# Second pass: output ring of four with a store semaphore per slot, and a new instruction order on the Scalar and Vector engines

A Trainium2 kernel in raw Bass, reviewed for correctness before it was run.

## The reference

~~~python
import numpy as np
import jax
import jax.numpy as jnp
def _softmax(x, axis=-1):
    return jax.nn.softmax(x, axis=axis)
def _gelu(x):
    return jax.nn.gelu(x, approximate=True)
def _silu(x):
    return jax.nn.silu(x)
def _sigmoid(x):
    return jax.nn.sigmoid(x)
def _layernorm(x, axis=-1, eps=1e-05):
    m = jnp.mean(x, axis=axis, keepdims=True)
    v = jnp.var(x, axis=axis, keepdims=True)
    return (x - m) / jnp.sqrt(v + eps)
def _scatter_add(tgt, idx, src, axis=0):
    return tgt.at[idx].add(src)
def _segment_sum(src, seg, n):
    return jax.ops.segment_sum(src, seg, n)
kernel_name = 'mk_seq_postln_d1_jaxref_r4_4725c7'
def setup_inputs(seed: int=0):
    np.random.seed(seed)
    _w = jnp.asarray
    def _L0_attn_setup():
        import jax, jax.numpy as jnp
        import numpy as np
        B, S, D, H = (4, 512, 256, 16)
        DH = D // H
        EPS = 1e-06
        def _phi(t):
            return jax.nn.elu(t) + 1.0
        key = jax.random.key(seed)
        ks = jax.random.split(key, 5)
        scale = 1.0 / np.sqrt(D)
        return {'x': jax.random.normal(ks[0], (B, S, D), dtype=jnp.float32), 'Wq': jax.random.normal(ks[1], (D, D), dtype=jnp.float32) * scale, 'Wk': jax.random.normal(ks[2], (D, D), dtype=jnp.float32) * scale, 'Wv': jax.random.normal(ks[3], (D, D), dtype=jnp.float32) * scale, 'Wo': jax.random.normal(ks[4], (D, D), dtype=jnp.float32) * scale}
    _L0_attn_in = _L0_attn_setup()
    def _L0_ffn_setup():
        import jax, jax.numpy as jnp
        import numpy as np
        EPS = 1e-05
        key = jax.random.key(seed)
        kx, kw, kb = jax.random.split(key, 3)
        B, S, K, N = (8, 2048, 256, 256)
        x = jax.random.normal(kx, (B, S, K), dtype=jnp.float32)
        W = jax.random.normal(kw, (N, K), dtype=jnp.float32) * 0.02
        weight_scale = jnp.maximum(jnp.max(jnp.abs(W), axis=1, keepdims=True) / 127.0, EPS)
        weight_int8 = jnp.clip(jnp.round(W / weight_scale), -128, 127).astype(jnp.int8)
        bias = jax.random.normal(kb, (N,), dtype=jnp.float32) * 0.01
        return {'x': x, 'weight_int8': weight_int8, 'weight_scale': weight_scale, 'bias': bias}
    _L0_ffn_in = _L0_ffn_setup()
    _d = {'L0_attn_x': _L0_attn_in['x'], 'L0_attn_Wq': _L0_attn_in['Wq'], 'L0_attn_Wk': _L0_attn_in['Wk'], 'L0_attn_Wv': _L0_attn_in['Wv'], 'L0_attn_Wo': _L0_attn_in['Wo'], 'L0_ffn_weight_int8': _L0_ffn_in['weight_int8'], 'L0_ffn_weight_scale': _L0_ffn_in['weight_scale'], 'L0_ffn_bias': _L0_ffn_in['bias']}
    _x0 = _d['L0_attn_x']
    _d['L0_attn_x'] = jax.random.normal(jax.random.fold_in(jax.random.key(seed), 1), (1, 4096, 256), dtype=_x0.dtype)
    del _x0
    return _d
def reference(L0_attn_x, L0_attn_Wq, L0_attn_Wk, L0_attn_Wv, L0_attn_Wo, L0_ffn_weight_int8, L0_ffn_weight_scale, L0_ffn_bias):
    def _L0_attn_ref(x, Wq, Wk, Wv, Wo):
        import jax, jax.numpy as jnp
        import numpy as np
        B, S, D, H = (4, 512, 256, 16)
        DH = D // H
        EPS = 1e-06
        def _phi(t):
            return jax.nn.elu(t) + 1.0
        b, s, d = x.shape
        q = _phi((x @ Wq).reshape(b, s, H, DH))
        k = _phi((x @ Wk).reshape(b, s, H, DH))
        v = (x @ Wv).reshape(b, s, H, DH)
        qT = jnp.moveaxis(q, 1, 0)
        kT = jnp.moveaxis(k, 1, 0)
        vT = jnp.moveaxis(v, 1, 0)
        S0 = jnp.zeros((b, H, DH, DH), dtype=x.dtype)
        z0 = jnp.zeros((b, H, DH), dtype=x.dtype)
        def step(carry, qkv):
            Smat, z = carry
            qt, kt, vt = qkv
            Smat = Smat + kt[..., :, None] * vt[..., None, :]
            z = z + kt
            num = jnp.einsum('bhd,bhde->bhe', qt, Smat)
            den = jnp.einsum('bhd,bhd->bh', qt, z)
            out = num / (den[..., None] + EPS)
            return ((Smat, z), out)
        _, outs = jax.lax.scan(step, (S0, z0), (qT, kT, vT))
        out = jnp.moveaxis(outs, 0, 1).reshape(b, s, d)
        return out @ Wo
    def _L0_ffn_ref(x, weight_int8, weight_scale, bias):
        import jax, jax.numpy as jnp
        import numpy as np
        EPS = 1e-05
        B, S, K = x.shape
        x2 = x.reshape(-1, K)
        x_scale = jnp.maximum(jnp.abs(x2).max() / 127.0, EPS)
        x_int8 = jnp.clip(jnp.round(x2 / x_scale), -128, 127).astype(jnp.int8)
        acc_i32 = jax.lax.dot_general(x_int8, weight_int8.T, dimension_numbers=(((1,), (0,)), ((), ())), preferred_element_type=jnp.int32)
        out = acc_i32.astype(jnp.float32) * x_scale * weight_scale.T
        out = out + bias
        return out.reshape(B, S, -1)
    x = L0_attn_x
    x = _layernorm(x + _L0_attn_ref(x, L0_attn_Wq, L0_attn_Wk, L0_attn_Wv, L0_attn_Wo), axis=-1)
    x = _layernorm(x + _L0_ffn_ref(x, L0_ffn_weight_int8, L0_ffn_weight_scale, L0_ffn_bias), axis=-1)
    return x
_drawn_inputs = setup_inputs
def setup_inputs(seed=0):
    import zlib
    import numpy as np
    out = dict(_drawn_inputs(seed))
    spreads = {}
    factors = {'L0_attn_Wq': 6.543, 'L0_attn_Wk': 3.508, 'L0_ffn_bias': 5.853}
    for name, (base, spread) in spreads.items():
        noise = np.random.default_rng([zlib.crc32(name.encode()), seed]).standard_normal(out[name].shape)
        drawn = base * np.exp(spread * noise) if base else spread * noise
        out[name] = jnp.asarray(drawn.astype(out[name].dtype))
    for name, factor in factors.items():
        out[name] = (out[name] * factor).astype(out[name].dtype)
    return out
~~~

## The kernel before

This version passed the check below.

~~~python
import concourse.bass as bass
from concourse import mybir
from contextlib import ExitStack
def linear_attention_int8_ffn_kernel(nc, x, xT, wq, wk, wv, wo, w8T, w_scale, bias, out):
    fp32, fp32r, bf16, int8 = (mybir.dt.float32, mybir.dt.float32r, mybir.dt.bfloat16, mybir.dt.int8)
    ALU = mybir.AluOpType
    ACT = mybir.ActivationFunctionType
    AX = mybir.AxisListType
    P = 128
    S, D = x.shape
    T = S // P
    DK = D // P
    DH = 16
    H = D // DH
    PAIRS = H // 2
    PR = 2 * DH
    PAD = 3 * DH
    RING = 4
    BANKS = 4
    LN_EPS, DEN_EPS, SCALE_FLOOR = 1e-5, 1e-6, 1e-5
    MAGIC = 1.5 * 2.0 ** 23
    G = T // 2
    with ExitStack() as ctx:
        def sb(name, shape, dt=fp32):
            return ctx.enter_context(nc.sbuf_tensor(name, shape, dt))
        def pb(name):
            return ctx.enter_context(nc.psum_tensor(name, [P, 512], fp32))
        def sem(name):
            return ctx.enter_context(nc.semaphore(name))
        X = sb("X", [P, T * D])
        xt = [sb(f"xt{i}", [P, DK, P]) for i in range(2)]
        W = sb("W", [P, DK, 4 * D])
        Whi = sb("Whi", [P, DK, 4 * D], fp32r)
        Wlo = sb("Wlo", [P, DK, 4 * D], fp32r)
        W8 = sb("W8", [P, DK, D // 4], mybir.dt.int32)
        Wb = sb("Wb", [P, DK, D], bf16)
        wscale = sb("wscale", [P, D])
        biasr = sb("biasr", [P, D])
        tri = sb("tri", [P, P])
        anti = sb("anti", [P, P])
        ident = sb("ident", [P, P])
        block_mask = sb("block_mask", [P, P])
        tri_r = sb("tri_r", [P, P], fp32r)
        anti_r = sb("anti_r", [P, P], fp32r)
        eps_col = sb("eps_col", [P, 1])
        magic_col = sb("magic_col", [P, 2])
        xhi = [sb(f"xhi{i}", [P, DK, P], fp32r) for i in range(2)]
        xlo = [sb(f"xlo{i}", [P, DK, P], fp32r) for i in range(2)]
        neg = [sb(f"neg{i}", [P, 2 * D]) for i in range(2)]
        ex = [sb(f"ex{i}", [P, 2 * D]) for i in range(2)]
        phi = [sb(f"phi{i}", [P, 2 * D]) for i in range(2)]
        khl = [sb(f"khl{i}", [P, 2, D], fp32r) for i in range(2)]
        vpad = [sb(f"vpad{i}", [P, PAIRS, PAD]) for i in range(RING)]
        qn = [sb(f"qn{i}", [P, D]) for i in range(2)]
        qz = sb("qz", [P, D])
        den = sb("den", [P, H])
        den_eps = sb("den_eps", [P, H])
        rden = sb("rden", [P, H])
        parity = sb("parity", [P, 2])
        kT = [sb(f"kT{i}", [P, 2, DK, P], fp32r) for i in range(2)]
        qThi = [sb(f"qThi{i}", [P, DK, 2, P], fp32r) for i in range(2)]
        qTlo = [sb(f"qTlo{i}", [P, DK, 2, P], fp32r) for i in range(2)]
        qT = [sb(f"qT{i}", [P, DK, P]) for i in range(RING)]
        state = [sb(f"state{i}", [P, DK, P]) for i in range(RING)]
        A = [sb(f"A{i}", [P, BANKS, 4, P]) for i in range(2)]
        oThi = sb("oThi", [P, DK, P], fp32r)
        oTlo = sb("oTlo", [P, DK, P], fp32r)
        xa = [sb(f"xa{i}", [P, D]) for i in range(2)]
        stats = sb("stats", [P, 6])
        mean_var = [sb(f"mean_var{i}", [P, 2]) for i in range(2)]
        var1 = sb("var1", [P, T])
        absmax = sb("absmax", [P, T])
        std1 = sb("std1", [P, T])
        rstd1 = sb("rstd1", [P, T])
        rowmax = sb("rowmax", [P, T])
        gmax = sb("gmax", [P, 1])
        gmax_all = sb("gmax_all", [P, 1])
        xs = sb("xs", [P, 1])
        inv_xs = sb("inv_xs", [P, 1])
        wxs = sb("wxs", [P, D])
        rinv = sb("rinv", [P, T])
        xv = [sb(f"xv{i}", [P, 2 * D]) for i in range(2)]
        xm = [sb(f"xm{i}", [P, 2 * D]) for i in range(2)]
        xi = [sb(f"xi{i}", [P, 2 * DK, P], bf16) for i in range(2)]
        ff = [sb(f"ff{i}", [P, 2 * D]) for i in range(2)]
        ffx = [sb(f"ffx{i}", [P, 2 * D]) for i in range(2)]
        r2 = [sb(f"r2{i}", [P, 2 * D]) for i in range(RING)]
        stats2 = sb("stats2", [P, 2, 6])
        mv2 = [sb(f"mv2{i}", [P, 2, 2]) for i in range(2)]
        std2 = [sb(f"std2{i}", [P, 2]) for i in range(2)]
        rstd2 = [sb(f"rstd2{i}", [P, 2]) for i in range(2)]
        shift2 = [sb(f"shift2{i}", [P, 2]) for i in range(2)]
        res = [sb(f"res{i}", [P, 2 * D]) for i in range(2)]
        QK = pb("QK")
        VP = pb("VP")
        ZS = pb("ZS")
        TA = pb("TA")
        TB = pb("TB")
        SC = [pb("SC0"), pb("SC1")]
        OY = pb("OY")
        xt_in = [sem("xt_in0"), sem("xt_in1")]
        x_in = [sem("x_in0"), sem("x_in1")]
        w_in = [sem(f"w_in{i}") for i in range(4)]
        ffn_in = sem("ffn_in")
        ones_set = sem("ones_set")
        consts = sem("consts")
        pads_zero = sem("pads_zero")
        w_hi_act = sem("w_hi_act")
        w_hi_dve = sem("w_hi_dve")
        w_lo = sem("w_lo")
        tri_ready = sem("tri_ready")
        x_hi = sem("x_hi")
        x_lo = sem("x_lo")
        qk_done = sem("qk_done")
        v_done = sem("v_done")
        exp_done = sem("exp_done")
        neg_done = sem("neg_done")
        phi_done = sem("phi_done")
        k_hi = sem("k_hi")
        k_lo = sem("k_lo")
        v_ready = sem("v_ready")
        z_done = sem("z_done")
        qz_done = sem("qz_done")
        den_done = sem("den_done")
        den_eps_done = sem("den_eps_done")
        rden_done = sem("rden_done")
        qn_ready = sem("qn_ready")
        kt_done = sem("kt_done")
        kt_hi = sem("kt_hi")
        kt_lo = sem("kt_lo")
        qt_done = sem("qt_done")
        qt_hi = sem("qt_hi")
        qt_lo = sem("qt_lo")
        qt_ready = sem("qt_ready")
        kv_done = sem("kv_done")
        state_ready = sem("state_ready")
        qs_done = sem("qs_done")
        score_done = sem("score_done")
        masked_dve = sem("masked_dve")
        copied_act = sem("copied_act")
        masked_pool = sem("masked_pool")
        av_done = sem("av_done")
        ot_hi = sem("ot_hi")
        ot_lo = sem("ot_lo")
        y_done = sem("y_done")
        xa_done = sem("xa_done")
        stats_done = sem("stats_done")
        mean_done = sem("mean_done")
        centred = sem("centred")
        absmax_done = sem("absmax_done")
        var_kept = sem("var_kept")
        wb_ready = sem("wb_ready")
        std1_done = sem("std1_done")
        rstd1_done = sem("rstd1_done")
        rowmax_done = sem("rowmax_done")
        gmax_done = sem("gmax_done")
        gall_done = sem("gall_done")
        xs_done = sem("xs_done")
        inv_done = sem("inv_done")
        wxs_done = sem("wxs_done")
        rinv_done = sem("rinv_done")
        xv_done = sem("xv_done")
        shift2_done = sem("shift2_done")
        clipped_dve = sem("clipped_dve")
        clipped_pool = sem("clipped_pool")
        xit_done = sem("xit_done")
        xi_ready = sem("xi_ready")
        ffn_done = sem("ffn_done")
        ff_done = sem("ff_done")
        ffx_done = sem("ffx_done")
        r2_done = sem("r2_done")
        stats2_done = sem("stats2_done")
        mv2_done = sem("mv2_done")
        std2_done = sem("std2_done")
        rstd2_done = sem("rstd2_done")
        res_done = sem("res_done")
        stored = [sem("stored0"), sem("stored1")]
        def wait(eng, s, v):
            if not isinstance(v, int) or v > 0:
                eng.wait_ge(s, v)
        def live(t, n=T):
            return not isinstance(t, int) or 0 <= t < n
        def early(n):
            return isinstance(n, int) and 1 <= n <= 2
        def ending(n):
            return isinstance(n, int) and n == T + 1
        def walk(eng, step, first, last, total, unroll):
            for n in range(first):
                step(n, n % unroll)
            with eng.Fori(first, last - unroll + 1, unroll) as n:
                for r in range(unroll):
                    step(n + r, r)
            for n in range(last, total):
                step(n, n % unroll)
        ON_ACT = (1,)
        ON_DVE = tuple(j for j in range(BANKS) if j not in ON_ACT)
        def taken(t, j):
            on, s = (ON_ACT, copied_act) if j in ON_ACT else (ON_DVE, masked_dve)
            return s, len(on) * t + on.index(j) + 1
        STEPS1 = T + 4
        STEPS2 = G + 6
        def pass1(eng, step, last=T):
            walk(eng, step, RING, last, STEPS1, RING)
        def pass2(eng, step):
            walk(eng, step, 2 * RING, G, STEPS2, RING)
        def tile_of(buf, t, n=1):
            return buf[:, bass.ds(t * D, n * D)]
        def pairs16(buf, first, n):
            v = buf[:, first:first + n, :].rearrange("p a (c e) -> p a c e", e=DH)
            return v[:, :, 0:PAD // DH:2, :]
        block = ctx.enter_context(nc.Block())
        @block.sync
        def _(sp):
            def load(n, b):
                if live(n):
                    wait(sp, x_lo, n - 1)
                    sp.dma_start(xt[b][:, :, :], xT[:, bass.ds(n * P, P)].rearrange("(k p) s -> p k s", p=P)).then_inc(xt_in[b], 16)
                    wait(sp, x_in[b], (n - b) * 8)
                    sp.dma_start(tile_of(X, n), x[bass.ds(n * P, P), :]).then_inc(x_in[b], 16)
            def load_w(i, w):
                sp.dma_start(W[:, :, i * D:(i + 1) * D], w.rearrange("(k p) n -> p k n", p=P)).then_inc(w_in[i], 16)
            def load_first(n):
                sp.dma_start(xt[n][:, :, :], xT[:, n * P:(n + 1) * P].rearrange("(k p) s -> p k s", p=P)).then_inc(xt_in[n], 16)
            load_first(0)
            load_w(0, wq)
            load_w(1, wk)
            load_w(2, wv)
            load_first(1)
            load_w(3, wo)
            for n in range(2):
                sp.dma_start(tile_of(X, n), x[n * P:(n + 1) * P, :]).then_inc(x_in[n], 16)
            sp.dma_start(W8[:, :, :], w8T.rearrange("(k p) n -> p k n", p=P)).then_inc(ffn_in, 16)
            sp.dma_start(wscale[:, :], w_scale).then_inc(ffn_in, 16)
            sp.dma_start(biasr[:, :], bias).then_inc(ffn_in, 16)
            with sp.Fori(2, T - 1, 2) as n:
                for b in range(2):
                    load(n + b, b)
            def store(g, r):
                h = g - 6
                if live(h, G):
                    c = r % 2
                    wait(sp, res_done, 2 * h + 2)
                    sp.dma_start(out[bass.ds(h * 2 * P, 2 * P), :].rearrange("(t p) d -> p t d", p=P),
                                 res[c][:, :].rearrange("p (t d) -> p t d", d=D)).then_inc(stored[c], 16)
            pass2(sp, store)
            for b in range(2):
                sp.wait_ge(stored[b], 16 * (G // 2))
        @block.gpsimd
        def _(pool):
            pool.wait_ge(ones_set, 4)
            pool.affine_select(out=tri[:, :], in_=tri[:, :], compare_op=ALU.is_ge, fill=0.0, base=0,
                               pattern=[[1, P]], channel_multiplier=-1).then_inc(consts, 1)
            pool.affine_select(out=anti[:, :], in_=anti[:, :], compare_op=ALU.is_gt, fill=0.0, base=0,
                               pattern=[[-1, P]], channel_multiplier=1).then_inc(consts, 1)
            pool.affine_select(out=ident[:, :], in_=ident[:, :], compare_op=ALU.is_equal, fill=0.0, base=0,
                               pattern=[[1, P]], channel_multiplier=-1).then_inc(consts, 1)
            bm = block_mask[:, :].rearrange("p (a e) -> p a e", e=DH)
            pool.affine_select(out=bm, in_=bm, compare_op=ALU.is_ge, fill=0.0, base=0,
                               pattern=[[-DH, P // DH], [0, DH]], channel_multiplier=1).then_inc(consts, 1)
            pool.wait_ge(consts, 4)
            pool.affine_select(out=bm, in_=bm, compare_op=ALU.is_ge, fill=0.0, base=DH - 1,
                               pattern=[[DH, P // DH], [0, DH]], channel_multiplier=-1).then_inc(consts, 1)
            def step(n, r):
                split_x(n + 1, (r + 1) % 2)
                b = r % 2
                t = n - 2
                if live(t):
                    for i, j in enumerate(ON_ACT):
                        wait(pool, copied_act, len(ON_ACT) * t + i + 1)
                        a = A[b][:, j, :, :]
                        pool.tensor_tensor(a, a, tri[:, :].unsqueeze(1).broadcast_to([P, 4, P]),
                                           ALU.mult).then_inc(masked_pool, 1)
            def split_x(n, b):
                if live(n):
                    wait(pool, x_hi, n + 1)
                    wait(pool, v_done, n - 1)
                    pool.tensor_tensor(xlo[b][:, :, :], xt[b][:, :, :], xhi[b][:, :, :].bitcast(fp32),
                                       ALU.subtract).then_inc(x_lo, 1)
            split_x(0, 0)
            pass1(pool, step, T - RING)
            pool.wait_ge(gmax_done, 1)
            pool.partition_all_reduce(gmax_all[:, :], gmax[:, :], P, bass.bass_isa.ReduceOp.max).then_inc(gall_done, 1)
            def group(g, r):
                if live(g, G):
                    wait(pool, xv_done, 2 * g + 2)
                    wait(pool, xit_done, g - 1)
                h = g - 4
                if live(h, G):
                    wait(pool, res_done, 2 * (h - RING + 1))
                    wait(pool, ffx_done, 2 * h + 2)
                    pool.tensor_tensor(r2[r][:, :].rearrange("p (t d) -> p t d", d=D),
                                       ffx[r % 2][:, :].rearrange("p (t d) -> p t d", d=D),
                                       biasr[:, :].unsqueeze(1).broadcast_to([P, 2, D]), ALU.add).then_inc(r2_done, 1)
                if live(g, G):
                    pool.tensor_scalar(xm[r % 2][:, D:2 * D], xv[r % 2][:, D:2 * D], MAGIC + 127.0, MAGIC - 128.0,
                                       ALU.min, ALU.max).then_inc(clipped_pool, 1)
            pass2(pool, group)
        @block.scalar
        def _(act):
            def k_transposed(n, r, b):
                t = n - 1
                if live(t):
                    wait(act, kt_done, t + 1)
                    wait(act, score_done, BANKS * (t - 1))
                    act.activation(kT[1 - b][:, 0, :, :].rearrange("p k s -> p (k s)"), TA[:, 0:D],
                                   ACT.Copy).then_inc(kt_hi, 1)
            def copy_scores(n, r, b):
                t = n - 2
                if live(t):
                    for j in ON_ACT:
                        wait(act, score_done, BANKS * t + j + 1)
                        wait(act, av_done, t - 1)
                        act.activation(A[b][:, j, :, :].rearrange("p h t -> p (h t)"), SC[j % 2][:, :],
                                       ACT.Copy).then_inc(copied_act, 1)
            def exponential(n, r, b):
                if live(n):
                    wait(act, qk_done, n + 1)
                    act.activation(neg[b][:, :], QK[:, :], ACT.Relu, scale=-1.0).then_inc(neg_done, 1)
                    wait(act, neg_done, n + 1)
                    wait(act, phi_done, n - 1)
                    act.activation(ex[b][:, :], neg[b][:, :], ACT.Exp, scale=-1.0).then_inc(exp_done, 1)
            def k_and_v(n, r, b):
                if live(n):
                    wait(act, phi_done, n + 1)
                    wait(act, z_done, 2 * (n - 1))
                    act.activation(khl[b][:, 0, :], phi[b][:, D:2 * D], ACT.Copy).then_inc(k_hi, 1)
                if live(n):
                    wait(act, v_done, n + 1)
                    wait(act, av_done, n - RING + 1)
                    act.activation(pairs16(vpad[r], 0, PAIRS),
                                   VP[:, 0:D].rearrange("p (a c e) -> p a c e", c=2, e=DH),
                                   ACT.Copy).then_inc(v_ready, 1)
            def q_transposed(n, r, b):
                t = n - 1
                if live(t):
                    wait(act, qt_done, t + 1)
                    wait(act, qs_done, t - RING + 1)
                    wait(act, score_done, BANKS * (t - 1))
                    src = TB[:, 0:D].rearrange("p (k t) -> p k t", k=DK)
                    act.activation(qT[(r - 1) % RING][:, :, :], src, ACT.Copy).then_inc(qt_ready, 1)
                    for odd in range(2):
                        act.activation(qThi[1 - b][:, :, odd, :], src, ACT.Copy,
                                       scale=parity[:, odd:odd + 1]).then_inc(qt_hi, 1)
            def split_next(n, r, b):
                split_x(n + 1, 1 - b)
            def step(n, r):
                b = r % 2
                t = n - 3
                if live(t):
                    wait(act, av_done, t + 1)
                    wait(act, y_done, t)
                    act.activation(oThi[:, :, :].rearrange("p k t -> p (k t)"), OY[:, 0:D],
                                   ACT.Copy).then_inc(ot_hi, 1)
                parts = [k_transposed, split_next, copy_scores, exponential, k_and_v, q_transposed]
                if early(n):
                    parts = [split_next, k_transposed, exponential, copy_scores, q_transposed, k_and_v]
                if early(n) and n == 2:
                    parts[1:3] = exponential, k_transposed
                for part in parts:
                    part(n, r, b)
            def split_x(n, b):
                if live(n):
                    wait(act, xt_in[b], (n - b) * 8 + 16)
                    wait(act, v_done, n - 1)
                    act.activation(xhi[b][:, :, :], xt[b][:, :, :], ACT.Copy).then_inc(x_hi, 1)
            split_x(0, 0)
            for i in (0, 2, 3):
                act.wait_ge(w_in[i], 16)
                act.activation(Whi[:, :, i * D:(i + 1) * D], W[:, :, i * D:(i + 1) * D], ACT.Copy).then_inc(w_hi_act, 1)
            act.wait_ge(pads_zero, RING + 1)
            act.wait_ge(tri_ready, 3)
            pass1(act, step, T - RING)
            act.wait_ge(var_kept, T)
            act.activation(std1[:, :], var1[:, :], ACT.Sqrt, bias=eps_col[:, 0:1]).then_inc(std1_done, 1)
            def group(g, r):
                b = r % 2
                if live(g, G):
                    wait(act, clipped_dve, g - 1)
                    wait(act, clipped_pool, g - 1)
                    for i in range(2):
                        act.activation(xv[b][:, i * D:(i + 1) * D], tile_of(X, 2 * g + i), ACT.Identity,
                                       bias=magic_col[:, 0:1], scale=rinv[:, bass.ds(2 * g + i, 1)]).then_inc(xv_done, 1)
                h = g - 2
                if live(h, G):
                    wait(act, xit_done, h + 1)
                    wait(act, ffn_done, h - 1)
                    act.activation(xi[b][:, :, :].rearrange("p k t -> p (k t)"), [TA, TB][b][:, :], ACT.Identity,
                                   bias=magic_col[:, 1:2]).then_inc(xi_ready, 1)
                h = g - 5
                if live(h, G):
                    c = 1 - b
                    wait(act, mv2_done, 2 * h + 2)
                    act.activation(std2[c][:, :], mv2[c][:, :, 1], ACT.Sqrt, bias=eps_col[:, 0:1]).then_inc(std2_done, 1)
                h = g - 6
                if live(h, G):
                    wait(act, shift2_done, h + 1)
                    wait(act, stored[b], (h - b) * 8)
                    for i in range(2):
                        act.activation(res[b][:, i * D:(i + 1) * D], r2[(r - 6) % RING][:, i * D:(i + 1) * D],
                                       ACT.Identity, bias=shift2[b][:, i:i + 1],
                                       scale=rstd2[b][:, i:i + 1]).then_inc(res_done, 1)
            act.wait_ge(rinv_done, 1)
            pass2(act, group)
        @block.vector
        def _(dve):
            for buf in (tri, anti, ident, block_mask):
                dve.memset(buf[:, :], 1.0).then_inc(ones_set, 1)
            for buf in vpad + [state[0]]:
                dve.memset(buf[:, :, :], 0.0).then_inc(pads_zero, 1)
            dve.memset(eps_col[:, :], LN_EPS).then_inc(ones_set, 1)
            for i, v in enumerate((MAGIC, -MAGIC)):
                dve.memset(magic_col[:, i:i + 1], v).then_inc(ones_set, 1)
            dve.wait_ge(consts, 5)
            dve.tensor_copy(tri_r[:, :], tri[:, :]).then_inc(tri_ready, 1)
            dve.tensor_copy(anti_r[:, :], anti[:, :]).then_inc(tri_ready, 1)
            dve.tensor_reduce(parity[:, :], block_mask[:, :].rearrange("p (a c e) -> p c a e", c=2, e=DH)[:, :, :, 0],
                              AX.X, ALU.add).then_inc(tri_ready, 1)
            dve.wait_ge(w_in[1], 16)
            dve.tensor_copy(Whi[:, :, D:2 * D], W[:, :, D:2 * D]).then_inc(w_hi_dve, 1)
            for i in range(4):
                cols = slice(i * D, (i + 1) * D)
                dve.wait_ge(*((w_hi_dve, 1) if i == 1 else (w_hi_act, (1, 0, 2, 3)[i])))
                dve.tensor_tensor(Wlo[:, :, cols], W[:, :, cols], Whi[:, :, cols].bitcast(fp32),
                                  ALU.subtract).then_inc(w_lo, 1)
            dve.wait_ge(ffn_in, 48)
            dve.tensor_copy(Wb[:, :, :], W8[:, :, :].bitcast(int8)).then_inc(wb_ready, 1)
            dve.wait_ge(pads_zero, RING + 1)
            dve.wait_ge(ones_set, 7)
            dve.wait_ge(tri_ready, 3)
            def mask(t, b, k):
                if k in ON_ACT:
                    return
                wait(dve, score_done, BANKS * t + k + 1)
                wait(dve, av_done, t - 1)
                dve.tensor_tensor(A[b][:, k, :, :], SC[k % 2][:, :].rearrange("p (h t) -> p h t", t=P),
                                  tri[:, :].unsqueeze(1).broadcast_to([P, 4, P]),
                                  ALU.mult).then_inc(masked_dve, 1)
            def k_low(n, r, b, c):
                if live(n):
                    wait(dve, k_hi, n + 1)
                    dve.tensor_tensor(khl[b][:, 1, :], phi[b][:, D:2 * D], khl[b][:, 0, :].bitcast(fp32),
                                      ALU.subtract).then_inc(k_lo, 1)
            def q_low(n, r, b, c):
                if live(n - 1):
                    for odd in range(2):
                        wait(dve, qt_hi, 2 * (n - 1) + odd + 1)
                        dve.scalar_tensor_tensor(out=qTlo[c][:, :, odd, :], in0=qT[(r - 1) % RING][:, :, :],
                                                 scalar=parity[:, odd:odd + 1],
                                                 in1=qThi[c][:, :, odd, :].bitcast(fp32),
                                                 op0=ALU.mult, op1=ALU.subtract).then_inc(qt_lo, 1)
            def centre(n, b):
                t = n - 4
                if live(t):
                    wait(dve, mean_done, t + 1)
                    dve.tensor_scalar(var1[:, bass.ds(t, 1)], mean_var[b][:, 1:2], 0.0, None,
                                      ALU.max).then_inc(var_kept, 1)
                    dve.tensor_scalar(tile_of(X, t), xa[b][:, :], mean_var[b][:, 0:1], None,
                                      ALU.subtract).then_inc(centred, 1)
            def greatest(n, b):
                t = n - 4
                if live(t):
                    wait(dve, centred, t + 1)
                    dve.tensor_reduce(absmax[:, bass.ds(t, 1)], tile_of(X, t), AX.X, ALU.max,
                                      apply_absolute_value=True).then_inc(absmax_done, 1)
            def step(n, r):
                b, c = r % 2, (r + 1) % 2
                t = n - 2
                if live(t) and live(t + 1):
                    wait(dve, kv_done, t + 1)
                    wait(dve, qs_done, t + 2 - RING)
                    dve.tensor_tensor(state[(r - 1) % RING][:, :, :], ZS[:, D:2 * D].rearrange("p (k e) -> p k e", e=P),
                                      block_mask[:, :].unsqueeze(1).broadcast_to([P, DK, P]),
                                      ALU.mult).then_inc(state_ready, 1)
                if live(n - 4):
                    wait(dve, xa_done, n - 3)
                    dve.bn_stats(stats[:, :], xa[b][:, :]).then_inc(stats_done, 1)
                    wait(dve, stats_done, n - 3)
                if live(n - 3):
                    wait(dve, ot_hi, n - 2)
                    dve.tensor_tensor(oTlo[:, :, :].rearrange("p k t -> p (k t)"), OY[:, 0:D],
                                      oThi[:, :, :].rearrange("p k t -> p (k t)").bitcast(fp32),
                                      ALU.subtract).then_inc(ot_lo, 1)
                if live(n - 4):
                    dve.bn_aggr(mean_var[b][:, :], stats[:, :]).then_inc(mean_done, 1)
                if live(n - 2):
                    mask(n - 2, b, 0)
                if live(n - 1):
                    wait(dve, z_done, 2 * n - 1)
                    dve.tensor_tensor(qz[:, :], ZS[:, 0:D], phi[c][:, 0:D], ALU.mult).then_inc(qz_done, 1)
                if not ending(n):
                    centre(n, b)
                if live(n - 1):
                    wait(dve, qz_done, n)
                    dve.tensor_reduce(den[:, :], qz[:, :].rearrange("p (h e) -> p h e", e=DH), AX.X,
                                      ALU.add).then_inc(den_done, 1)
                if live(n - 1):
                    wait(dve, kt_hi, n)
                    dve.tensor_tensor(kT[c][:, 1, :, :].rearrange("p k s -> p (k s)"), TA[:, 0:D],
                                      kT[c][:, 0, :, :].rearrange("p k s -> p (k s)").bitcast(fp32),
                                      ALU.subtract).then_inc(kt_lo, 1)
                if live(n - 1):
                    wait(dve, den_done, n)
                    dve.tensor_scalar(den_eps[:, :], den[:, :], DEN_EPS, None, ALU.add).then_inc(den_eps_done, 1)
                if live(n - 2):
                    mask(n - 2, b, 1)
                if live(n - 1):
                    wait(dve, den_eps_done, n)
                    dve.reciprocal(rden[:, :], den_eps[:, :]).then_inc(rden_done, 1)
                if not ending(n):
                    greatest(n, b)
                if live(n - 1):
                    wait(dve, rden_done, n)
                    wait(dve, qt_done, n - 2)
                    dve.tensor_tensor(qn[c][:, :].rearrange("p (h e) -> p h e", e=DH),
                                      phi[c][:, 0:D].rearrange("p (h e) -> p h e", e=DH),
                                      rden[:, :].unsqueeze(2).broadcast_to([P, H, DH]),
                                      ALU.mult).then_inc(qn_ready, 1)
                if live(n):
                    wait(dve, exp_done, n + 1)
                    wait(dve, kv_done, n - 1)
                    dve.scalar_tensor_tensor(out=phi[b][:, :], in0=QK[:, :], scalar=1.0, in1=ex[b][:, :],
                                             op0=ALU.add, op1=ALU.max).then_inc(phi_done, 1)
                if live(n - 2):
                    mask(n - 2, b, 2)
                t = n - 3
                if live(t):
                    wait(dve, y_done, t + 1)
                    wait(dve, x_in[c], (t - c) * 8 + 16)
                    dve.tensor_tensor(xa[c][:, :], OY[:, D:2 * D], tile_of(X, t), ALU.add).then_inc(xa_done, 1)
                if live(n - 2):
                    mask(n - 2, b, 3)
                if ending(n):
                    centre(n, b)
                    greatest(n, b)
                for part in ((q_low, k_low) if early(n) else (k_low, q_low)):
                    part(n, r, b, c)
            pass1(dve, step)
            dve.wait_ge(std1_done, 1)
            dve.reciprocal(rstd1[:, :], std1[:, :]).then_inc(rstd1_done, 1)
            dve.wait_ge(rstd1_done, 1)
            dve.wait_ge(absmax_done, T)
            dve.tensor_tensor(rowmax[:, :], absmax[:, :], rstd1[:, :], ALU.mult).then_inc(rowmax_done, 1)
            dve.wait_ge(rowmax_done, 1)
            dve.tensor_reduce(gmax[:, :], rowmax[:, :], AX.X, ALU.max).then_inc(gmax_done, 1)
            dve.wait_ge(gall_done, 1)
            dve.tensor_scalar(xs[:, :], gmax_all[:, :], 1.0 / 127.0, SCALE_FLOOR, ALU.mult, ALU.max).then_inc(xs_done, 1)
            dve.wait_ge(xs_done, 1)
            dve.reciprocal(inv_xs[:, :], xs[:, :]).then_inc(inv_done, 1)
            dve.wait_ge(inv_done, 1)
            dve.tensor_scalar(rinv[:, :], rstd1[:, :], inv_xs[:, 0:1], None, ALU.mult).then_inc(rinv_done, 1)
            dve.tensor_scalar(wxs[:, :], wscale[:, :], xs[:, 0:1], None, ALU.mult).then_inc(wxs_done, 1)
            dve.wait_ge(rinv_done, 1)
            dve.wait_ge(wxs_done, 1)
            def group(g, r):
                b = r % 2
                c = 1 - b
                h = g - 3
                if live(h, G):
                    wait(dve, ffn_done, h + 1)
                    dve.tensor_tensor(ff[c][:, :].rearrange("p (t d) -> p t d", d=D),
                                      SC[c][:, :].rearrange("p (t d) -> p t d", d=D),
                                      wxs[:, :].unsqueeze(1).broadcast_to([P, 2, D]),
                                      ALU.mult).then_inc(ff_done, 1)
                    wait(dve, ff_done, h + 1)
                    wait(dve, r2_done, h - 1)
                h = g - 5
                if live(h, G):
                    wait(dve, std2_done, h + 1)
                    dve.reciprocal(rstd2[c][:, :], std2[c][:, :]).then_inc(rstd2_done, 1)
                h = g - 3
                if live(h, G):
                    for i in range(2):
                        dve.scalar_tensor_tensor(out=ffx[c][:, i * D:(i + 1) * D], in0=tile_of(X, 2 * h + i),
                                                 scalar=rstd1[:, bass.ds(2 * h + i, 1)], in1=ff[c][:, i * D:(i + 1) * D],
                                                 op0=ALU.mult, op1=ALU.add).then_inc(ffx_done, 1)
                if live(g, G):
                    wait(dve, xv_done, 2 * g + 1)
                    wait(dve, xit_done, g - 1)
                    dve.tensor_scalar(xm[b][:, 0:D], xv[b][:, 0:D], MAGIC + 127.0, MAGIC - 128.0,
                                      ALU.min, ALU.max).then_inc(clipped_dve, 1)
                h = g - 4
                if live(h, G):
                    wait(dve, r2_done, h + 1)
                    for i in range(2):
                        dve.bn_stats(stats2[:, i, :], r2[r][:, i * D:(i + 1) * D]).then_inc(stats2_done, 1)
                    wait(dve, stats2_done, 2 * h + 2)
                h = g - 5
                if live(h, G):
                    wait(dve, rstd2_done, h + 1)
                    dve.scalar_tensor_tensor(out=shift2[c][:, :], in0=mv2[c][:, :, 0], scalar=-1.0, in1=rstd2[c][:, :],
                                             op0=ALU.mult, op1=ALU.mult).then_inc(shift2_done, 1)
                h = g - 4
                if live(h, G):
                    for i in range(2):
                        dve.bn_aggr(mv2[b][:, i, :], stats2[:, i, :]).then_inc(mv2_done, 1)
            pass2(dve, group)
        @block.tensor
        def _(pe):
            def project(b, bank, width, first, lo_parts=None):
                for i, (xs_, w) in enumerate(((xhi, Whi), (xlo, Whi), (xhi, Wlo))):
                    if i == 2 and lo_parts:
                        pe.wait_ge(w_lo, lo_parts)
                    for k in range(DK):
                        mm = pe.matmul(bank[:, 0:width], xs_[b][:, k, :], w[:, k, first:first + width],
                                       start=(i == 0 and k == 0), stop=(i == 2 and k == DK - 1))
                return mm
            def scores(t, b, j):
                before = taken(t, j - 2) if j >= 2 else taken(t - 1, j + 2)
                wait(pe, *before)
                r = PR * j
                for k in range(DK):
                    for i, (side, q) in enumerate(((0, qThi), (0, qTlo), (1, qThi))):
                        mm = pe.matmul(SC[j % 2][:, k * D:(k + 1) * D], kT[b][r:r + PR, side, k, :],
                                       q[b][r:r + PR, k, :, :].rearrange("p e t -> p (e t)"),
                                       start=(k == 0 and i == 0), stop=(i == 2), skip_group_check=True)
                mm.then_inc(score_done, 1)
            def values(t, b, r):
                wait(pe, masked_dve, len(ON_DVE) * (t + 1))
                wait(pe, masked_pool, len(ON_ACT) * (t + 1))
                for k in range(DK):
                    for odd in range(2):
                        for j in range(BANKS):
                            mm = pe.matmul(OY[PR * j:PR * (j + 1), k * P:(k + 1) * P],
                                           vpad[r][:, 4 * k + j, odd * DH:odd * DH + PR],
                                           A[b][:, j, 2 * k + odd, :], start=False, stop=True,
                                           tile_position=(0, PR * j), skip_group_check=True)
                mm.then_inc(av_done, 1)
            def project_qk(n, b):
                if live(n):
                    wait(pe, x_lo, n + 1)
                    wait(pe, phi_done, n)
                    first = isinstance(n, int) and n == 0
                    project(b, QK, 2 * D, 0, 2 if first else None).then_inc(qk_done, 1)
            def project_out(n):
                t = n - 3
                if live(t):
                    if isinstance(t, int) and t == 0:
                        pe.wait_ge(w_lo, 4)
                    wait(pe, ot_lo, t + 1)
                    for i, (o, w) in enumerate(((oThi, Whi), (oThi, Wlo), (oTlo, Whi))):
                        for k in range(DK):
                            mm = pe.matmul(OY[:, D:2 * D], o[:, k, :], w[:, k, 3 * D:4 * D],
                                           start=(i == 0 and k == 0), stop=(i == 2 and k == DK - 1),
                                           skip_group_check=True)
                    mm.then_inc(y_done, 1)
            def step(n, r):
                b, c = r % 2, (r + 1) % 2
                if early(n):
                    project_qk(n, b)
                t = n - 3
                if live(t):
                    wait(pe, qt_ready, t + 1)
                    wait(pe, state_ready, t)
                    wait(pe, xa_done, t)
                    for k in range(DK):
                        mm = pe.matmul(OY[:, k * P:(k + 1) * P], state[(r - 3) % RING][:, k, :],
                                       qT[(r - 3) % RING][:, k, :], start=(k == 0), stop=True,
                                       skip_group_check=True)
                    mm.then_inc(qs_done, 1)
                    values(t, c, (r - 3) % RING)
                t = n - 2
                if live(t):
                    wait(pe, qt_lo, 2 * (t + 1))
                    wait(pe, kt_lo, t + 1)
                    scores(t, b, 0)
                t = n - 1
                if live(t):
                    wait(pe, k_lo, t + 1)
                    wait(pe, state_ready, t)
                    for i in range(2):
                        mm = pe.matmul(ZS[:, 0:D], tri_r[:, :], khl[c][:, i, :],
                                       start=(isinstance(t, int) and t == 0 and i == 0), stop=True,
                                       skip_group_check=True)
                    mm.then_inc(z_done, 1)
                    wait(pe, kt_lo, t)
                    for k in range(DK):
                        mm = pe.transpose(TA[:, k * P:(k + 1) * P], phi[c][:, D + k * P:D + (k + 1) * P], ident[:, :])
                    mm.then_inc(kt_done, 1)
                if live(n - 2):
                    scores(n - 2, b, 1)
                if not early(n):
                    project_qk(n, b)
                if ending(n):
                    project_out(n)
                if live(n - 2):
                    scores(n - 2, b, 2)
                if live(n):
                    start = isinstance(n, int) and n == 0
                    wait(pe, v_ready, n)
                    if start:
                        pe.wait_ge(w_hi_act, 2)
                    project(b, VP, D, 2 * D, 3 if start else None).then_inc(v_done, 1)
                if not ending(n):
                    project_out(n)
                t = n - 1
                if live(t):
                    wait(pe, qn_ready, t + 1)
                    wait(pe, qt_hi, 2 * t)
                    for k in range(DK):
                        mm = pe.transpose(TB[:, k * P:(k + 1) * P], qn[c][:, k * P:(k + 1) * P], ident[:, :])
                    mm.then_inc(qt_done, 1)
                if live(n - 2):
                    scores(n - 2, b, 3)
                t = n - 1
                if live(t):
                    wait(pe, qz_done, t + 1)
                    for i in range(2):
                        mm = pe.matmul(ZS[:, 0:D], anti_r[:, :], khl[c][:, i, :], start=False, stop=True,
                                       skip_group_check=True)
                    mm.then_inc(z_done, 1)
                    wait(pe, v_ready, t + 1)
                    for k in range(DK):
                        mm = pe.matmul(ZS[:, D + k * P:D + (k + 1) * P], phi[c][:, D + k * P:D + (k + 1) * P],
                                       pairs16(vpad[(r - 1) % RING], 4 * k, 4), start=False, stop=True,
                                       skip_group_check=True)
                    mm.then_inc(kv_done, 1)
            pe.wait_ge(pads_zero, RING + 1)
            pe.wait_ge(w_hi_act, 1)
            pe.wait_ge(w_hi_dve, 1)
            pe.wait_ge(tri_ready, 2)
            pass1(pe, step)
            def group(g, r):
                b = r % 2
                c = 1 - b
                h = g - 1
                if live(h, G):
                    wait(pe, clipped_dve, h + 1)
                    wait(pe, clipped_pool, h + 1)
                    wait(pe, xi_ready, h - 1)
                    for j in range(2 * DK):
                        mm = pe.transpose([TA, TB][c][:, j * P:(j + 1) * P], xm[c][:, j * P:(j + 1) * P], ident[:, :])
                    mm.then_inc(xit_done, 1)
                h = g - 2
                if live(h, G):
                    wait(pe, xi_ready, h + 1)
                    wait(pe, ff_done, h - 1)
                    for i in range(2):
                        for k in range(DK):
                            mm = pe.matmul(SC[b][:, i * D:(i + 1) * D], xi[b][:, i * DK + k, :], Wb[:, k, :],
                                           start=(i == 0 and k == 0), stop=(k == DK - 1), skip_group_check=True)
                    mm.then_inc(ffn_done, 1)
            pe.wait_ge(wb_ready, 1)
            pass2(pe, group)
def kernel(L0_attn_x, L0_attn_Wq, L0_attn_Wk, L0_attn_Wv, L0_attn_Wo,
           L0_ffn_weight_int8, L0_ffn_weight_scale, L0_ffn_bias):
    import numpy as np
    import concourse.bacc as bacc
    from concourse import mybir
    from concourse.bass_utils import run_bass_kernel_spmd
    x = np.ascontiguousarray(L0_attn_x)
    batch, s, d = x.shape
    x = x.reshape(batch * s, d)
    arrays = {
        "x": x,
        "xT": np.ascontiguousarray(x.T),
        "wq": np.ascontiguousarray(L0_attn_Wq),
        "wk": np.ascontiguousarray(L0_attn_Wk),
        "wv": np.ascontiguousarray(L0_attn_Wv),
        "wo": np.ascontiguousarray(L0_attn_Wo),
        "w8T": np.ascontiguousarray(np.asarray(L0_ffn_weight_int8).T).view(np.int32),
        "w_scale": np.ascontiguousarray(np.broadcast_to(np.asarray(L0_ffn_weight_scale).reshape(1, d), (128, d))),
        "bias": np.ascontiguousarray(np.broadcast_to(np.asarray(L0_ffn_bias).reshape(1, d), (128, d))),
    }
    nc = bacc.Bacc("TRN2", target_bir_lowering=False, num_devices=1)
    args = [nc.dram_tensor(f"in_{k}", a.shape, mybir.dt.from_np(a.dtype), kind="ExternalInput").ap()
            for k, a in arrays.items()]
    out = nc.dram_tensor("out", (batch * s, d), mybir.dt.float32, kind="ExternalOutput").ap()
    linear_attention_int8_ffn_kernel(nc, *args, out)
    r = run_bass_kernel_spmd(nc, [{f"in_{k}": a for k, a in arrays.items()}], core_ids=[0])
    return r.results[0]["out"].reshape(batch, s, d)
~~~

## The change

The second pass (int8 feed-forward, residual, second layernorm) should stall less. The result buffer `res` grows from two slots to four, each with its own `stored` semaphore, so ScalarE need not wait on a recent store. On ScalarE the small square root of the second layernorm moves to the head of each group. On VectorE the clip and `bn_stats` move ahead of the dependent chain, so that independent work fills the time between a producer and its consumer.

~~~diff
--- before.py
+++ after.py
@@ -89,9 +89,9 @@
         mv2 = [sb(f"mv2{i}", [P, 2, 2]) for i in range(2)]
         std2 = [sb(f"std2{i}", [P, 2]) for i in range(2)]
         rstd2 = [sb(f"rstd2{i}", [P, 2]) for i in range(2)]
         shift2 = [sb(f"shift2{i}", [P, 2]) for i in range(2)]
-        res = [sb(f"res{i}", [P, 2 * D]) for i in range(2)]
+        res = [sb(f"res{i}", [P, 2 * D]) for i in range(RING)]
         QK = pb("QK")
         VP = pb("VP")
         ZS = pb("ZS")
         TA = pb("TA")
@@ -173,9 +173,9 @@
         mv2_done = sem("mv2_done")
         std2_done = sem("std2_done")
         rstd2_done = sem("rstd2_done")
         res_done = sem("res_done")
-        stored = [sem("stored0"), sem("stored1")]
+        stored = [sem(f"stored{i}") for i in range(RING)]
         def wait(eng, s, v):
             if not isinstance(v, int) or v > 0:
                 eng.wait_ge(s, v)
         def live(t, n=T):
@@ -237,15 +237,15 @@
                     load(n + b, b)
             def store(g, r):
                 h = g - 6
                 if live(h, G):
-                    c = r % 2
+                    c = (r - 6) % RING
                     wait(sp, res_done, 2 * h + 2)
                     sp.dma_start(out[bass.ds(h * 2 * P, 2 * P), :].rearrange("(t p) d -> p t d", p=P),
                                  res[c][:, :].rearrange("p (t d) -> p t d", d=D)).then_inc(stored[c], 16)
             pass2(sp, store)
-            for b in range(2):
-                sp.wait_ge(stored[b], 16 * (G // 2))
+            for c in range(RING):
+                sp.wait_ge(stored[c], 16 * (G // RING))
         @block.gpsimd
         def _(pool):
             pool.wait_ge(ones_set, 4)
             pool.affine_select(out=tri[:, :], in_=tri[:, :], compare_op=ALU.is_ge, fill=0.0, base=0,
@@ -373,8 +373,13 @@
             act.wait_ge(var_kept, T)
             act.activation(std1[:, :], var1[:, :], ACT.Sqrt, bias=eps_col[:, 0:1]).then_inc(std1_done, 1)
             def group(g, r):
                 b = r % 2
+                h = g - 5
+                if live(h, G):
+                    c = 1 - b
+                    wait(act, mv2_done, 2 * h + 2)
+                    act.activation(std2[c][:, :], mv2[c][:, :, 1], ACT.Sqrt, bias=eps_col[:, 0:1]).then_inc(std2_done, 1)
                 if live(g, G):
                     wait(act, clipped_dve, g - 1)
                     wait(act, clipped_pool, g - 1)
                     for i in range(2):
@@ -385,19 +390,15 @@
                     wait(act, xit_done, h + 1)
                     wait(act, ffn_done, h - 1)
                     act.activation(xi[b][:, :, :].rearrange("p k t -> p (k t)"), [TA, TB][b][:, :], ACT.Identity,
                                    bias=magic_col[:, 1:2]).then_inc(xi_ready, 1)
-                h = g - 5
-                if live(h, G):
-                    c = 1 - b
-                    wait(act, mv2_done, 2 * h + 2)
-                    act.activation(std2[c][:, :], mv2[c][:, :, 1], ACT.Sqrt, bias=eps_col[:, 0:1]).then_inc(std2_done, 1)
                 h = g - 6
                 if live(h, G):
                     wait(act, shift2_done, h + 1)
-                    wait(act, stored[b], (h - b) * 8)
+                    c = (r - 6) % RING
+                    wait(act, stored[c], (h - c) * (16 // RING))
                     for i in range(2):
-                        act.activation(res[b][:, i * D:(i + 1) * D], r2[(r - 6) % RING][:, i * D:(i + 1) * D],
+                        act.activation(res[c][:, i * D:(i + 1) * D], r2[c][:, i * D:(i + 1) * D],
                                        ACT.Identity, bias=shift2[b][:, i:i + 1],
                                        scale=rstd2[b][:, i:i + 1]).then_inc(res_done, 1)
             act.wait_ge(rinv_done, 1)
             pass2(act, group)
@@ -560,31 +561,35 @@
                     dve.tensor_tensor(ff[c][:, :].rearrange("p (t d) -> p t d", d=D),
                                       SC[c][:, :].rearrange("p (t d) -> p t d", d=D),
                                       wxs[:, :].unsqueeze(1).broadcast_to([P, 2, D]),
                                       ALU.mult).then_inc(ff_done, 1)
-                    wait(dve, ff_done, h + 1)
-                    wait(dve, r2_done, h - 1)
-                h = g - 5
-                if live(h, G):
-                    wait(dve, std2_done, h + 1)
-                    dve.reciprocal(rstd2[c][:, :], std2[c][:, :]).then_inc(rstd2_done, 1)
-                h = g - 3
-                if live(h, G):
-                    for i in range(2):
-                        dve.scalar_tensor_tensor(out=ffx[c][:, i * D:(i + 1) * D], in0=tile_of(X, 2 * h + i),
-                                                 scalar=rstd1[:, bass.ds(2 * h + i, 1)], in1=ff[c][:, i * D:(i + 1) * D],
-                                                 op0=ALU.mult, op1=ALU.add).then_inc(ffx_done, 1)
                 if live(g, G):
                     wait(dve, xv_done, 2 * g + 1)
                     wait(dve, xit_done, g - 1)
                     dve.tensor_scalar(xm[b][:, 0:D], xv[b][:, 0:D], MAGIC + 127.0, MAGIC - 128.0,
                                       ALU.min, ALU.max).then_inc(clipped_dve, 1)
                 h = g - 4
                 if live(h, G):
+                    wait(dve, mv2_done, 2 * h)
                     wait(dve, r2_done, h + 1)
                     for i in range(2):
                         dve.bn_stats(stats2[:, i, :], r2[r][:, i * D:(i + 1) * D]).then_inc(stats2_done, 1)
-                    wait(dve, stats2_done, 2 * h + 2)
+                h = g - 3
+                if live(h, G):
+                    wait(dve, ff_done, h + 1)
+                    wait(dve, r2_done, h - 1)
+                h = g - 5
+                if live(h, G):
+                    wait(dve, std2_done, h + 1)
+                    dve.reciprocal(rstd2[c][:, :], std2[c][:, :]).then_inc(rstd2_done, 1)
+                h = g - 3
+                if live(h, G):
+                    for i in range(2):
+                        dve.scalar_tensor_tensor(out=ffx[c][:, i * D:(i + 1) * D], in0=tile_of(X, 2 * h + i),
+                                                 scalar=rstd1[:, bass.ds(2 * h + i, 1)], in1=ff[c][:, i * D:(i + 1) * D],
+                                                 op0=ALU.mult, op1=ALU.add).then_inc(ffx_done, 1)
+                if live(g - 4, G):
+                    wait(dve, stats2_done, 2 * (g - 4) + 2)
                 h = g - 5
                 if live(h, G):
                     wait(dve, rstd2_done, h + 1)
                     dve.scalar_tensor_tensor(out=shift2[c][:, :], in0=mv2[c][:, :, 0], scalar=-1.0, in1=rstd2[c][:, :],
~~~

## The check

The check is the build for the chip, then a run in the instruction-level simulator with its race detector on. The run must end, and the outputs must be finite and agree with the reference within bounds. The ways it can end:

A. it passes
B. a data race: two accesses to the same memory (SBUF, PSUM or DRAM) that nothing orders, a PSUM bank conflict among them
C. a semaphore race: a wait that different increments can meet, or an increment or clear that is not ordered with a wait and can change what the wait sees
D. deadlock or hang: instructions wait on each other for ever, whether the build finds the cycle, the simulator stops, or the run times out
E. NaN or inf turns up in an output or on the way
F. wrong values: finite, but they differ from the reference by more than the check allows
G. a read of memory that was never written or still holds another tile's data, or an access out of bounds
H. the build refuses the kernel: no space, an operand or instruction that the hardware rules do not allow, or a check of the builder such as low-precision accumulation
I. the chip stops the program with an error

## The review, before the run

Sizes: T = 32, G = 16, RING = 4. `pass2` runs groups 0–7 unrolled, a `Fori` at n = 8 and 12, then groups 16–21. In the loop n is a multiple of 4, so `r` equals g mod 4.

**`res` and `stored`.** Both sides use `c = (r - 6) % RING`, which is h mod 4 for h = g-6. ScalarE waits `stored[c] >= (h - c) * (16 // RING)`. For h = c + 4k that is 16k, exactly the k earlier stores of the slot. The next store on the slot needs `res_done` 2h+2, which follows that wait, so two stores never share a semaphore in flight. At n = 8, r = 0 the value is (8-8)*4 = 0; pass 1 already issues register waits of 0 (`qs_done`, `t - RING + 1` at n = 4). The final wait is 16*(16//4) = 64, and each slot has four stores. `r2[c]` is the former `r2[(r - 6) % RING]`. `shift2[b]` and `rstd2[b]` still match the parity of h.

**Deadlock.**
- ScalarE group g first waits `mv2_done` 2(g-4), produced at the end of VectorE group g-1. Its other inputs come from PE g-1, GpSimd g-2, VectorE g-1 and the store of h-4.
- GpSimd group g needs `xv_done` from ScalarE group g and `ffx_done` 2(g-3) from VectorE g-1.
- VectorE group g needs ScalarE g (`xv_done`, `std2_done`), GpSimd g (`r2_done` g-3) and PE g-1 (`ffn_done` g-2).
- PE group g needs `xi_ready` from ScalarE g, `ff_done` and `clipped_dve` from VectorE g-1, and `clipped_pool` from GpSimd g-1.

Within one group the order is ScalarE, then GpSimd and PE, then VectorE. No edge goes back, and the tail `live` guards match on both sides.

**Buffers touched by the moves.**
- `stats2`: `bn_stats` now runs before the `std2_done` wait that used to separate it from the previous `bn_aggr`. The added `wait(dve, mv2_done, 2 * h)` covers the aggregates of h-1. The read back is still guarded by `stats2_done`.
- `mv2`: `shift2` reads it after `std2_done`, which ScalarE posts after `mv2_done`. This also holds at g = 20, where the new wait is not issued. The overwrite two groups later follows the next `std2_done`.
- `std2`: ScalarE rewrites it two groups later, after `mv2_done` from VectorE group g+1. That lies behind the reciprocal of group g.
- `rstd2`, `shift2`: the rewrite in VectorE g+2 waits `std2_done` from ScalarE g+2, which sits behind the `res` activations of g+1 in ScalarE order. The old code relied on the same order. Pass 1 relies on in-order completion too: `q_low` reads `qT` after waiting only on `qt_hi`.
- `ff`: the read after the write still has `wait(dve, ff_done, h + 1)`. Its reuse is ordered through `r2_done` of the group between.
- `ffx`: the write still follows `wait(dve, r2_done, h - 1)`.
- `xm`, `xv`: the waits `xv_done` 2g+1, `xit_done` g-1 and the clip counts moved with their instructions.
- `r2`: GpSimd's `res_done` 2(h-3) frees the slot of h-4.
- PSUM: the guards on SC (`ff_done` h-1) and TA/TB (`xi_ready` h-1) are unchanged.

The Trainium skill, "VectorE: DVE Perf Modes", says same-engine program order alone does not make a read after a write safe. Every moved VectorE read of VectorE data keeps a semaphore path.

**Space and numerics.** SBUF comes to about 170 KiB per partition with 4 KiB added, below the roughly 208 KiB stated in "SBUF — State Buffer". Semaphores number about 85. Every operand and arithmetic operation is the same, so values do not change, and no buffer is read before its first write.

**Least trusted place:** reuse of `rstd2` and `shift2`, which rests on ScalarE order, now with `res` directly before the square root. The chain closes as shown above.

A 92%, B 3%, C 1%, D 2%, E 0.3%, F 0.7%, G 0.3%, H 0.5%, I 0.2%

Forecast: A.

## The result

The version passed the check.

## An earlier try

An earlier version of this change failed with a data race:

~~~text
RaceCondition: Single-core race (core 0)
WRITE(stats2) without proper synchronization with prior op READ(stats2) which is DVE instruction #823, but this WRITE is only synchronized with DVE instructions through #821.
Prior Instruction I-1969 : DVE BNStatsAggregate out=[dt.float32@mv21_set:[[4, 128], [1, 2]]] in=[dt.float32@stats2_set:[[12, 128], [1, 6]]]  update:S[mv2_done]++1
Current Instruction I-1976 : DVE BNStats wait:S[r2_done]>=13 out=[dt.float32@stats2_set:[[12, 128], [1, 6]]] in=[dt.float32@r20_set:[[512, 128], [1, 256]]]  update:S[stats2_done]++1
~~~

From that version to this one:

~~~diff
--- before.py
+++ after.py
@@ -569,6 +569,7 @@
                                       ALU.min, ALU.max).then_inc(clipped_dve, 1)
                 h = g - 4
                 if live(h, G):
+                    wait(dve, mv2_done, 2 * h)
                     wait(dve, r2_done, h + 1)
                     for i in range(2):
                         dve.bn_stats(stats2[:, i, :], r2[r][:, i * D:(i + 1) * D]).then_inc(stats2_done, 1)
~~~

## Which parts matter

Each of these was run through the same check:

- the change without its part at lines 177 to 241 (from `stored = [sem("stored0"), sem("stored1")]`) of the kernel before: was refused by the build ("IndexError: list index out of range /   line 773, in kernel: linear_attention_int8_ffn_kernel(nc, *args, out) /   line 212, in linear_attention_int8_ffn_kernel: @block.sync")
- the change without its part at lines 377 to 393 (from `if live(g, G):`) of the kernel before: passed the check
- the change without its part at lines 564 to 586 (from `wait(dve, ff_done, h + 1)`) of the kernel before: passed the check

## Why

The check passed, so every access pair it met was ordered and the values agreed. The earlier try shows one place where the reordering had gone wrong.

**`stats2`.** The change moves `bn_stats` ahead of `wait(dve, std2_done, h + 1)`. In the kernel before, that wait in group g proved that ScalarE had seen `mv2_done` 2(g-4), so the previous group's two `bn_aggr` reads were finished. The earlier try had the move without a replacement, and the detector reported `WRITE(stats2)` against `prior op READ(stats2)`. The only difference from that version to this one is `wait(dve, mv2_done, 2 * h)`.

The trip can be counted. The late write carries `wait:S[r2_done]>=13`, so h + 1 = 13, h = 12 and g = 16. The earlier read wrote `mv21`, which fits h = 11 in group 15.

Group 16 is the first in which VectorE issues no clip, because `live(g, G)` is false there. In groups 5 to 15 the clip's `wait(dve, xv_done, 2 * g + 1)` comes before `bn_stats`. On ScalarE, `xv` of group g follows the moved square root, which waited `mv2_done` 2(g-4) = 2h. The protection was therefore there by way of ScalarE.

In group 16 the waits left before `bn_stats` fall short:
- `ffn_done` 14 reaches ScalarE's group 15, which had waited only for `mv2_done` 22.
- `r2_done` 13 reaches `ffx_done` 26, which VectorE posts before the aggregates of group 15.

The added line asks for `mv2_done` 24, which is those aggregates. By the same count it also decides groups 17 to 19. This account of why group 16 came first is read from the code; the report names only the pair.

**What the left-out parts show.**
- Without the ScalarE move (lines 377 to 393) the kernel passed. `xv_done` then no longer carries `mv2_done` 2h, and the explicit wait suffices alone.
- Without the VectorE move (lines 564 to 586), which takes the added wait with it, the kernel passed. The old place of the `std2_done` wait does the work there.
- Without lines 177 to 241 the build gave `IndexError: list index out of range` under `@block.sync`. Two semaphores were left while `for c in range(RING):` still indexes four. That shows only that these edits belong together; it says nothing about the ordering of the ring.

**The `res` ring.** ScalarE and SP both use `c = (r - 6) % RING`. The guard `(h - c) * (16 // RING)` gives 16k for h = c + 4k, the number the k earlier stores of the slot deliver. The closing wait is 64 for four stores per slot.

Had the factor stayed 8, h = 4 would ask slot 0 for 32 while one store had given 16. ScalarE waits before the `res` activations of h = 4. The store that would bring 32 comes after SP's wait for `res_done` 10, which those activations post. Both would wait for ever (not run).

Four slots on two semaphores would let two stores in flight fill one count. The Trainium skill, "DMA: Bandwidth & Descriptors", advises one semaphore per in-flight slot for that reason (not run here).

**`rstd2` and `shift2`.** The `res` activations of h read them in ScalarE group h+6. VectorE rewrites them in group h+7, after `wait(dve, std2_done, h + 1)`, where h is now two greater. The square root that meets it stands after those activations in ScalarE order. Moving it to the head of the group keeps that order, and the pass agrees.

**Not settled.** No run gives timings, so whether the change stalls less is open. No run tests the `res` ring alone, without both reorderings.

## On a chip

No chip run is shown, so speed is open. The reuse of `rstd2` and `shift2` rests on ScalarE finishing `res` before a later square root posts `std2_done`; the Trainium skill, "PSUM — Partial Sum Buffer", calls the ScalarE queue strict FIFO, but nothing shown tests this pair on silicon.

## The review in hindsight

The forecast was right, and the deciding step is the `stats2` bullet: "`bn_stats` now runs before the `std2_done` wait that used to separate it from the previous `bn_aggr`. The added `wait(dve, mv2_done, 2 * h)` covers the aggregates of h-1." That is the pair the earlier try failed on, and the line that cures it.

Its ranking did not match the earlier try. It gave least trust to `rstd2` and `shift2`, whose order the moves leave as it was. The failure on record was at `stats2`, where a wait had been moved away and a single new line replaced it.

It also did not count which trips need that line. Groups 5 to 15 are covered through `xv_done` as well; groups 16 to 19 have only the new wait. The guard `if live(g, G):` around the clip shows this.

## What to carry to other kernels

When an instruction is moved ahead of a wait, list every older access that wait was ordering, including on buffers its own line does not name; here a `std2_done` wait was guarding `stats2`. Repeat the list for the draining trips, because a neighbouring wait that covers the pair may sit under a guard that turns false there. When a ring grows, change its length, slot index, semaphores, per-slot count and closing wait together.
